# A change to a kernel

A Trainium2 kernel in raw Bass. Each change is traced through the code before it is run; then its result is given, and at the end why.

## The inputs

The reference program's inputs, by name, type and shape:

~~~text
L0_attn_a_x: float32 [8, 256, 128]
L0_attn_a_Wq: float32 [128, 128]
L0_attn_a_bq: float32 [128]
L0_attn_a_Wk: float32 [128, 128]
L0_attn_a_bk: float32 [128]
L0_attn_a_Wv: float32 [128, 128]
L0_attn_a_bv: float32 [128]
L0_attn_a_Wo: float32 [128, 128]
L0_attn_a_bo: float32 [128]
L0_attn_b_Wq: float32 [128, 128]
L0_attn_b_Wk: float32 [128, 128]
L0_attn_b_Wv: float32 [128, 128]
L0_attn_b_Wo: float32 [128, 128]
L0_ffn_ln1_w: float32 [128]
L0_ffn_ln1_b: float32 [128]
L0_ffn_ln2_w: float32 [128]
L0_ffn_ln2_b: float32 [128]
L0_ffn_w_qkv: float32 [128, 384]
L0_ffn_b_qkv: float32 [384]
L0_ffn_w_o: float32 [128, 128]
L0_ffn_b_o: float32 [128]
L0_ffn_w_gate: float32 [128, 8]
L0_ffn_w1: float32 [8, 128, 512]
L0_ffn_b1: float32 [8, 512]
L0_ffn_w2: float32 [8, 512, 128]
L0_ffn_b2: float32 [8, 128]
~~~

## The kernel

This version passes the check below. Parts that the changes do not touch are left out, as marked.

~~~python
import concourse.bass as bass
from concourse import mybir
from contextlib import ExitStack
F32 = mybir.dt.float32
F32R = mybir.dt.float32r
U32 = mybir.dt.uint32
ALU = mybir.AluOpType
ACT = mybir.ActivationFunctionType
AX = mybir.AxisListType
P = 128
D = 128
NB = 8
T = 256
TT = T // P
NT = NB * TT
H = 16
HD = D // H
SL = 32
HG = P // SL
# ... lines 20 to 22 left out
E = 8
FF = 512
FC = FF // P
BLK = 512
NBLK = NB * T // BLK
BT = BLK // P
EPS = 1e-5
SCALE = float(HD) ** -0.5
LAYERS = ["rope", "ffn", "cov", "ffn"]
EXP_SCALE = {"rope": SCALE, "ffn": SCALE, "cov": 1.0 / HD}
KB = 3
ROUND = float(1 << 23)
VB = 4
# ... lines 36 to 41 stand in the diff
LAG = 4
NXG, NW, NGB, NY, NYG = 2, 7, 5, 6, 8
XG = 4
GROUP = [(half * NTL + i, min(XG, NTL - i)) for half in range(2) for i in range(0, NTL, XG)]
NGRP = len(GROUP)
GROUP_OF = {first: q for q, (first, _) in enumerate(GROUP)}
class Event:
    def __init__(self, sem, per):
        self.sem = sem
        self.per = per if isinstance(per, dict) else {k: per for k in LAYERS}
    def after(self, layer, b, k=None):
        per = self.per.get(LAYERS[layer], 0)
        return sum(NB * self.per.get(LAYERS[l], 0) for l in range(layer)) + b * per + (per if k is None else k)
class BlockEvent:
    def __init__(self, sem, per, n=NBLK):
        self.sem = sem
        self.per = per
        self.n = n
    def after(self, ph, j, k=None):
        return (ph * self.n + j) * self.per + (self.per if k is None else k)
def need(eng, event, layer, b, k=None):
    v = event.after(layer, b, k)
    if v > 0:
        eng.wait_ge(event.sem, v)
class Bank:
    def __init__(self):
        self.free = None
    def take(self, eng):
        if self.free is not None:
            need(eng, *self.free)
    def give(self, event, layer, b, k=None):
        self.free = (event, layer, b, k)
class Ring:
# ... lines 75 to 77 left out
        self.place = {}
    def take(self, eng, key):
        i = self.turn % len(self.banks)
        self.turn += 1
        self.place[key] = i
        self.banks[i].take(eng)
        return i
    def give(self, key, event, layer, b, k=None):
        self.banks[self.place[key]].give(event, layer, b, k)
def build(nc, d, out):
    ctx = ExitStack()
    with ctx:
        def sb(name, shape, dt=F32):
            return ctx.enter_context(nc.sbuf_tensor(name, shape, dt))
# ... lines 92 to 95 left out
        def sem(name):
            return ctx.enter_context(nc.semaphore(name))
        def event(name, per):
            return Event(sem(name), per)
        X = sb("X", [P, NB, TT, D])
# ... lines 101 to 117 left out
        iota = sb("iota", [P, E])
# ... lines 119 to 140 left out
        G = sb("G", [P, NGB, FC, P])
# ... lines 142 to 152 left out
        XT = sb("XT", [P, NXG, XG, D])
        XTT = sb("XTT", [P, 2, XG, P])
        Yb = sb("Yb", [P, NY, D])
        Yg = sb("Yg", [P, NYG, D])
        OH = sb("OH", [P, NT, 2, E])
        SH = sb("SH", [P, NT, 2])
        sortc = sb("sortc", [P, 3 * P + E + E * E + NTL])
        below, earlier_groups, ones = (sortc[:, k * P:k * P + P] for k in range(3))
        of_expert = sortc[:, 3 * P:3 * P + E]
        upto = sortc[:, 3 * P + E:3 * P + E + E * E].rearrange("p (e f) -> p e f", e=E)
        tile_no = sortc[:, 3 * P + E + E * E:3 * P + E + E * E + NTL]
        totals = sb("totals", [P, P])
        ntiles = sb("ntiles", [P, 2, E])
# ... lines 166 to 178 stand in the diff
        idx = sb("idx", [P, BT, E], U32)
        gap = sb("gap", [P, BT])
        second = sb("second", [P, BT])
        denom = sb("denom", [P, BT])
        pick = sb("pick", [P, BT, E])
        WE = sb("WE", [P, NT, E])
        WT = sb("WT", [E, 2, BT, P])
# ... lines 186 to 200 left out
        x_in = [sem(f"x_in{k}") for k in range(NXG)]
# ... lines 202 to 204 left out
        scattered = [sem(f"scattered{k}") for k in range(2)]
        zero_set = sem("zero_set")
        zeroed = sem("zeroed")
# ... lines 208 to 229 left out
        scores = event("scores", H)
# ... lines 231 to 241 left out
        ln3_stats = event("ln3_stats", {"ffn": 4})
        u_ready = event("u_ready", {"ffn": 7})
# ... lines 244 to 246 left out
        gate_copied = event("gate_copied", ffn_only)
        folded = BlockEvent(sem("folded"), NFOLD)
# ... lines 249 to 256 stand in the diff
        hid_act = BlockEvent(sem("hid_act"), FC, NAT)
        expert = BlockEvent(sem("expert"), 1, NAT)
        evacuated = BlockEvent(sem("evacuated"), 1, NAT)
        mixed = BlockEvent(sem("mixed"), 2 * TT, NB)
        weT = BlockEvent(sem("weT"), 1)
        weT_copied = BlockEvent(sem("weT_copied"), 1)
        b2mix = BlockEvent(sem("b2mix"), 1)
        b2_added = BlockEvent(sem("b2_added"), 1)
# ... lines 265 to 268 left out
        def act_bank(*key):
            return bankE[:, ring_e.place[key]].rearrange("p k q -> p (k q)")
        def dve_bank(*key):
            return bankR[:, ring_r.place[key]]
        def sequences(ph, s):
            return [(2 * ph + x // NB, x % NB) if 0 <= x < 2 * NB else None for x in range(s - 5, s + 1)]
        STEPS = 2 * NB + 5
# ... lines 276 to 281 stand in the diff
            q = max(q for q, (first, _) in enumerate(GROUP) if first <= at)
            return q, at - GROUP[q][0]
        def own_steps(ph):
            return range(FILL if ph else 0, STEPS - DRAIN)
        ring_e, ring_r = Ring(HG), Ring(3)
        block = ctx.enter_context(nc.Block())
        @block.sync
        def _(sp):
            xin = d["x"].rearrange("b (t p) d -> p b t d", p=P)
            for b in range(NB):
                sp.dma_start(X[:, b], xin[:, b]).then_inc(in_x[b], 16)
            sp.dma_start(w_gate[:], d["w_gate"]).then_inc(in_ffn, 16)
            sp.dma_start(w_qkv["ffn"][:], d["w_qkv_ffn"]).then_inc(in_ffn, 16)
            sp.dma_start(w_o["ffn"][:], d["w_o_ffn"]).then_inc(in_ffn, 16)
            sp.dma_start(b_qkv["ffn"][:], d["b_qkv_ffn"]).then_inc(in_ffn, 16)
            sp.dma_start(b_o["ffn"][:], d["b_o_ffn"]).then_inc(in_ffn, 16)
            sp.dma_start(lncols[:], d["lncols"]).then_inc(in_ffn, 16)
            sp.dma_start(w_qkv["cov"][:], d["w_qkv_cov"]).then_inc(in_cov, 16)
            sp.dma_start(w_o["cov"][:], d["w_o_cov"]).then_inc(in_cov, 16)
            sp.dma_start(w2[:], d["w2"].rearrange("e (c p) d -> p (e c) d", p=P)).then_inc(in_moe, 16)
# ... lines 302 to 311 stand in the diff
                    sp.dma_start(QT[SHIFT:P:SL, kq(layer, b), 2 * half + g, :].bitcast(U32),
                                 MT[HG * g:HG * g + HG, b % 2, half, :].bitcast(U32)).then_inc(shifted[half].sem, 16)
            def load_x(ph, q):
                half, i = divmod(GROUP[q][0], NTL)
                n, k = GROUP[q][1], (ph * NGRP + q) % NXG
# ... lines 317 to 329 stand in the diff
            for ph in range(2):
                for s in range(STEPS):
                    u, t, a, m, n, p = sequences(ph, s)
# ... lines 333 to 349 left out
            for b in range(NB):
                need(sp, mixed, 1, b)
                sp.dma_start(dst[:, b], X[:, b]).then_inc(out_done, 16)
            sp.wait_ge(out_done, NB * 16)
        @block.tensor
        def _(pe):
            mm = nc.tensor.matmul
# ... lines 357 to 359 left out
            def do_scores(layer, b, i):
                if i % 4 == 0:
                    need(pe, shifted[i // 4], layer, b)
                for h in (2 * i, 2 * i + 1):
# ... lines 364 to 368 left out
                    k.then_inc(scores.sem, 1)
# ... lines 370 to 478 left out
            def do_gate(layer, b):
                if LAYERS[layer] == "ffn":
# ... lines 481 to 486 left out
                    ring_r.give(("gate", layer, b), gate_copied, layer, b)
            def do_fold():
                pe.wait_ge(in_ffn, 6 * 16)
                pe.wait_ge(ready_pool, 6)
# ... lines 491 to 497 stand in the diff
                if n:
                    do_zT(*n)
# ... lines 500 to 502 left out
                    do_scores(*a, 1)
                if m:
# ... lines 505 to 512 stand in the diff
                    do_proj(*n)
                if a:
# ... lines 515 to 522 left out
                    do_raw(*m, 2)
                if t:
# ... lines 525 to 530 stand in the diff
                    do_scores(*a, 4)
                if m:
# ... lines 533 to 567 left out
                    do_wo(*t)
                if n and LAYERS[n[0]] == "rope":
# ... lines 570 to 593 stand in the diff
                k.then_inc(x_turned.sem, 1)
                ring_e.give(("x", ph, q), x_copied, ph, q)
            def hidden(ph, at):
# ... lines 597 to 601 left out
                ring_e.take(pe, ("hid", ph, at))
                for c in range(FC):
                    k = mm(act_bank("hid", ph, at)[:, c * P:c * P + P], W1[:, n % NW, c * P:c * P + P],
                           XTT[:, (ph * NGRP + q) % 2, j, :], start=True, stop=True)
                k.then_inc(hid.sem, 1)
                ring_e.give(("hid", ph, at), hid_act, ph, at)
# ... lines 608 to 614 stand in the diff
                for c in range(FC):
                    k = mm(dve_bank("out", ph, at)[:, 0:D], G[:, (ph * NAT + at) % NGB, c, :],
                           w2[:, bass.ds(e * FC + c, 1), :].rearrange("p o d -> p (o d)"),
                           start=(c == 0), stop=(c == FC - 1))
                k.then_inc(expert.sem, 1)
                ring_r.give(("out", ph, at), evacuated, ph, at)
# ... lines 621 to 634 left out
            def drain(ph, i):
# ... lines 636 to 638 left out
                if i == 4:
                    do_gate(layer, NB - 2)
# ... lines 641 to 650 stand in the diff
                    do_b2(ph, (i - 3) // 4 - 1)
            def fill(layer, i):
# ... lines 653 to 664 left out
            def mixture(ph):
# ... lines 666 to 669 left out
                do_weT(ph, 1)
                do_outT(layer, NB - 1)
# ... lines 672 to 677 stand in the diff
                    turn_x(ph, half * NGRP // 2 + 1)
                    for at in range(half * NTL, half * NTL + LEAD):
                        hidden(ph, at)
                    for at in range(half * NTL, half * NTL + NTL):
                        if at % NTL + LEAD < NTL:
# ... lines 683 to 691 left out
            for ph in range(2):
                for s in own_steps(ph):
                    if ph == 0 and s == 8:
                        pe.wait_ge(in_moe, 4 * 16)
# ... lines 696 to 704 stand in the diff
            act.dma_start(w_qkv["rope"][:], d["w_qkv_rope"]).then_inc(in_rope, 16)
            act.dma_start(ident[:], d["ident"]).then_inc(in_rope, 16)
# ... lines 707 to 713 left out
            def do_exp(layer, b, i):
                for h in (2 * i, 2 * i + 1):
                    need(act, scores, layer, b, h + 1)
                    need(act, pv, layer, b, h // HG - 1)
                    nc.scalar.activation(Pr[:, (h // HG) % 2, h % HG],
                                         act_bank("S", layer, b, h).rearrange("p (k q) -> p k q", k=TT), ACT.Exp,
                                         scale=EXP_SCALE[LAYERS[layer]]).then_inc(exped.sem, 1)
            def do_pv(layer, b, half):
# ... lines 722 to 724 left out
                copy(OT[:, half, :], bankO[:, half * T:half * T + T]).then_inc(pv_copied.sem, 1)
            def do_mT(layer, b, half):
# ... lines 727 to 730 left out
                copy(MT[:, b % 2, half, :], act_bank("mT", layer, b, half)[0:2 * HG, 0:T]).then_inc(mT_copied.sem, 1)
# ... lines 732 to 745 left out
            def do_onT(layer, b):
                need(act, onT, layer, b)
                need(act, wo, layer, b, 0)
                copy(OnT[:], act_bank("onT", layer, b)[:, 0:T]).then_inc(onT_copied.sem, 1)
# ... lines 750 to 757 left out
            def step(u, t, a, m, n, p):
                if a:
                    do_exp(*a, 0)
                if n:
                    do_zT(*n)
                if a:
                    do_exp(*a, 1)
                    do_mT(*a, 1)
                if t:
                    do_pv(*t, 1)
                if a:
                    do_exp(*a, 2)
                    do_exp(*a, 3)
                    do_exp(*a, 4)
                if u:
                    do_uT(*u)
                if a:
                    do_exp(*a, 5)
                if n and LAYERS[n[0]] != "rope":
                    do_kT(*n)
                if a:
                    do_pv(*a, 0)
                if m:
                    do_mT(*m, 0)
                if a:
                    do_exp(*a, 6)
                if t:
                    do_onT(*t)
                if n:
                    if LAYERS[n[0]] == "rope":
                        do_kT(*n)
                    else:
                        do_qT(*n)
                if a:
                    do_exp(*a, 7)
                if block_of(u) is not None:
                    do_gate_exp(*block_of(u))
                if n and LAYERS[n[0]] == "rope":
                    do_qT(*n)
# ... lines 797 to 849 left out
            def mixture(ph):
# ... lines 851 to 855 left out
                for half in range(2):
# ... lines 857 to 862 left out
                    for at in range(half * NTL, half * NTL + NTL):
                        if at % NTL + 2 < NTL:
                            hidden(ph, at + 2)
                        if group_at(at) is not None:
                            copy_x(ph, group_at(at))
                        if at % NTL >= LAG:
                            store(ph, at - LAG)
                        drain(ph, at)
                        if ph == 0:
# ... lines 872 to 879 stand in the diff
        def _(dve):
            v = nc.vector
            tt = v.tensor_tensor
# ... lines 883 to 885 left out
            v.tensor_copy(ident_r[:].rearrange("p (x q) -> p x q", x=2),
                          ident[:].unsqueeze(1).broadcast_to([P, 2, P])).then_inc(w_rope, 1)
            v.tensor_copy(w_hi["rope"][:], w_qkv["rope"][:]).then_inc(w_rope, 1)
            dve.wait_ge(w_rope, 2)
            tt(w_lo["rope"][:], w_qkv["rope"][:], as32(w_hi["rope"][:]), ALU.subtract).then_inc(w_rope, 1)
# ... lines 891 to 918 left out
            def do_proj(layer, b):
# ... lines 920 to 923 left out
                for t in range(TT):
# ... lines 925 to 928 left out
                    else:
                        tt(dst, src, b_qkv[kind][:], ALU.add).then_inc(proj_copied.sem, 1)
# ... lines 931 to 940 left out
            def rotate(layer, b, c, x):
# ... lines 942 to 944 left out
                own, table = ((R1, ropeA), (R2, ropeB))[x]
                tt(flat(own[:, c:c + 1]), rope_operands(heads(QKV[:, c:c + 1]))[x], flat(table[:, c:c + 1]),
                   ALU.mult).then_inc(roped.sem, 1)
            def turn(layer, b, part):
                if LAYERS[layer] == "cov":
                    qk, sq = heads(QKV[:, 0:2]), R1[:, 0:2].rearrange("p c t h x -> p (c t h) x")
                    if part == 0:
                        need(dve, proj_copied, layer, b)
                        v.scalar_tensor_tensor(sq, qk, 1.0 / (HD - 1), qk, ALU.mult, ALU.mult).then_inc(squared.sem, 1)
                    else:
                        need(dve, squared, layer, b, 1)
                        v.tensor_reduce(hsq[:], sq, AX.X, ALU.add).then_inc(squared.sem, 1)
            def do_max(layer, b, i):
                for h in (2 * i, 2 * i + 1):
                    need(dve, raw, layer, b, h + 1)
                    v.tensor_reduce(M[:, b % 2, :, h], dve_bank("raw", layer, b, h).rearrange("p (t k) -> p t k", t=TT),
                                    AX.X, ALU.max, negate=True).then_inc(maxed.sem, 1)
            def divide(layer, b):
# ... lines 963 to 970 left out
                for k in range(2):
                    at_k = k * (HD + 1)
                    tt(on[:, :, k], o[:, :, :, at_k:at_k + HD],
                       rd[:, :, k].unsqueeze(3).broadcast_to([P, 2 * TT, HG, HD]), ALU.mult).then_inc(divided.sem, 1)
            def residual(layer, b):
# ... lines 976 to 978 left out
                tt(dst[:, b], dve_bank("wo", layer, b)[:, 0:T].rearrange("p (t d) -> p t d", t=TT), dst[:, b],
                   ALU.add).then_inc(res.sem, 1)
# ... lines 981 to 985 left out
            def do_fold():
                dve.wait_ge(fold, 1)
                tt(b_qkv["ffn"][:].rearrange("p c d -> p (c d)"), dve_bank("fold")[:, 0:3 * D],
                   b_qkv["ffn"][:].rearrange("p c d -> p (c d)"), ALU.add).then_inc(folded.sem, 1)
            def centre_w():
                dve.wait_ge(in_cov, 2 * 16)
                w = w_qkv["cov"][:, 0:2 * D].rearrange("p (h x) -> p h x", x=HD)
                v.tensor_reduce(wmean[:], w, AX.X, ALU.add).then_inc(w_cov, 1)
                dve.wait_ge(w_cov, 1)
                v.tensor_scalar(wmean[:], wmean[:], 1.0 / HD, None, ALU.mult).then_inc(w_cov, 1)
                dve.wait_ge(w_cov, 2)
                tt(w, w, wmean[:].unsqueeze(2).broadcast_to([P, 2 * H, HD]), ALU.subtract).then_inc(w_cov, 1)
            def late(p):
                return p and p[0] == 2 and p[1] >= HB
# ... lines 1000 to 1009 stand in the diff
                if m:
                    do_max(*m, 1)
# ... lines 1012 to 1019 left out
                    turn(*n, 1)
                if t:
# ... lines 1022 to 1027 stand in the diff
                    rotate(*n, 0, 0)
                if m:
                    do_max(*m, 4)
# ... lines 1031 to 1038 left out
                    do_max(*m, 5)
                if rope:
                    rotate(*n, 2, 0)
# ... lines 1042 to 1049 stand in the diff
                    do_max(*m, 6)
                if t:
                    residual(*t)
                    norm3_in(*t)
            def choose(ph, j):
# ... lines 1055 to 1060 left out
                for t in range(BT):
                    v.max(top[:, t, :], lg[:, t, :]).then_inc(gated.sem, 1)
                for t in range(BT):
                    need(dve, gated, ph, j, t + 1)
                    v.max_index(idx[:, t, :], top[:, t, :], lg[:, t, :]).then_inc(gated.sem, 1)
                tt(gap[:], top[:, :, 1], top[:, :, 0], ALU.subtract).then_inc(gated.sem, 1)
            def weigh(ph, j):
                k, we = GAPS, WE[:, j * BT:j * BT + BT, :]
                io = iota[:].unsqueeze(1).broadcast_to([P, BT, E])
                def across(c):
# ... lines 1071 to 1077 stand in the diff
                tt(OH[:, js, 0, :], io, across(idx[:, :, 0]), ALU.is_equal).then_inc(gated.sem, 1)
                tt(OH[:, js, 1, :], io, across(idx[:, :, 1]), ALU.is_equal).then_inc(gated.sem, 1)
                need(dve, gated, ph, j, k + 1)
                v.reciprocal(SH[:, js, 0], denom[:]).then_inc(gated.sem, 1)
                need(dve, gated, ph, j, k + 4)
                tt(SH[:, js, 1], SH[:, js, 0], second[:], ALU.mult).then_inc(gated.sem, 1)
                if ph:
                    need(dve, weT, ph - 1, j)
                tt(we, OH[:, js, 0, :], across(SH[:, js, 0]), ALU.mult).then_inc(gated.sem, 1)
                need(dve, gated, ph, j, k + 5)
# ... lines 1088 to 1130 stand in the diff
                need(dve, u_ready, 2 * ph + 1, 2 * j + 1)
                tt(xt[:, j], dve_bank("b2", ph, j).rearrange("p (t d) -> p t d", t=BT), xt[:, j],
                   ALU.add).then_inc(b2_added.sem, 1)
            def evacuate(ph, at):
# ... lines 1135 to 1138 left out
                v.tensor_copy(Yb[:, n % NY], dve_bank("out", ph, at)[:, 0:D]).then_inc(evacuated.sem, 1)
            def combine(ph, b):
                need(dve, b2_added, ph, b // 2)
                for t in range(TT):
                    for k in range(2):
# ... lines 1144 to 1147 left out
                        v.scalar_tensor_tensor(X[:, b, t, :], Yg[:, n % NYG], SH[:, b * TT + t, k:k + 1], X[:, b, t, :],
                                               ALU.mult, ALU.add).then_inc(mixed.sem, 1)
            def drain(ph, i):
# ... lines 1151 to 1153 left out
                if i == 6:
                    do_gate(layer, NB - 1)
# ... lines 1156 to 1165 stand in the diff
                if i == 4:
                    combine(0, 0)
# ... lines 1168 to 1181 left out
            def mixture(ph):
                layer = 2 * ph + 1
                weigh(ph, 2)
# ... lines 1185 to 1190 stand in the diff
                    evacuate(ph, at)
                    drain(ph, at)
                    if ph == 0:
                        fill(layer + 1, at - NTL)
                    if ph and at - NTL in (9, 13, 17, 21):
                        combine(ph, (at - NTL - 9) // 4)
                if ph:
                    for b in range(HB, NB):
                        combine(ph, b)
            for ph in range(2):
                for s in own_steps(ph):
                    if ph == 0 and s == 6:
                        centre_w()
# ... lines 1204 to 1217 stand in the diff
            g.memset(as32(Kst[:, :, :, SHIFT:SHIFT + 1]), 1.0).then_inc(ready_pool, 1)
            def moments(ev, layer, b, mv, sm, k):
                g.tensor_scalar(sm[:, 0], mv[:, :, 1], EPS, None, ALU.add).then_inc(ev.sem, 1)
# ... lines 1221 to 1223 left out
                g.tensor_scalar(sm[:, 2], sm[:, 1], -1.0, None, ALU.mult).then_inc(ev.sem, 1)
                need(pool, ev, layer, b, k + 3)
                g.tensor_tensor(sm[:, 3], mv[:, :, 0], sm[:, 2], ALU.mult).then_inc(ev.sem, 1)
                need(pool, ev, layer, b, k + 4)
            def normalise(ev, dst, src, sm):
                for t in range(TT):
                    g.tensor_scalar(dst[:, t, :], src[:, t, :], sm[:, 1, t:t + 1], sm[:, 3, t:t + 1],
                                    ALU.mult, ALU.add).then_inc(ev.sem, 1)
            def norm(layer, b):
# ... lines 1233 to 1239 left out
                if kind == "ffn":
                    g.tensor_tensor(sm[:, 4], mv[:, :, 1], sm[:, 1], ALU.mult).then_inc(ev.sem, 1)
                    need(pool, ev, layer, b, 7)
                    g.tensor_tensor(sm[:, 5], sm[:, 4], sm[:, 1], ALU.mult).then_inc(ev.sem, 1)
                    need(pool, ev, layer, b, 8)
                    g.tensor_scalar(sm[:, 6], sm[:, 5], EPS, None, ALU.add).then_inc(ev.sem, 1)
# ... lines 1246 to 1248 left out
                    for t in range(TT):
                        g.tensor_scalar(Z[:, t, :], Y[:, t, :], sm[:, 7, t:t + 1], 1.0,
                                        ALU.mult, ALU.mult).then_inc(ev.sem, 1)
# ... lines 1252 to 1258 left out
                g.tensor_tensor(Zhl[:, b % 2, 1], Z[:], as32(Zhl[:, b % 2, 0]), ALU.subtract).then_inc(ev.sem, 1)
                if kind != "cov":
# ... lines 1261 to 1263 left out
                    g.tensor_tensor(dst, src, b_o[kind][:].unsqueeze(1).broadcast_to([P, TT, D]),
                                    ALU.add).then_inc(ev.sem, 1)
# ... lines 1266 to 1268 left out
            def rotated(layer, b, c):
                need(pool, roped, layer, b, {1: 2, 0: 4, 2: 6}[c])
                r1, r2 = (r[:, c].rearrange("p t h x -> p (t h x)") for r in (R1, R2))
                g.tensor_tensor(r1, r1, r2, ALU.add).then_inc(stacked.sem, 1)
# ... lines 1273 to 1297 left out
            def stack_q(layer, b):
# ... lines 1299 to 1308 left out
                g.tensor_tensor(qs[:, :, 2 * HD:3 * HD], qv, as32(qs[:, :, 0:HD]), ALU.subtract).then_inc(ev.sem, 1)
                if kind == "cov":
                    hq = hsq[:, 0:STH].unsqueeze(2)
                    g.tensor_copy(qs[:, :, 24:26], hq.broadcast_to([P, STH, 2])).then_inc(ev.sem, 1)
                    need(pool, ev, layer, b, k + 3)
                    g.tensor_tensor(qs[:, :, 26:27], hq, as32(qs[:, :, 24:25]), ALU.subtract).then_inc(ev.sem, 1)
# ... lines 1315 to 1331 left out
            def unrope(layer, b):
                if LAYERS[layer] == "rope":
# ... lines 1334 to 1336 left out
                    for x, (dst, table) in enumerate(((O1, ropeA), (O2, ropeB))):
                        g.tensor_tensor(dst[:].rearrange("p t h (u w) -> p (t h) u w", u=2),
                                        on[:, :, :, x].unsqueeze(2).broadcast_to([P, TT * H, 2, HD // 2]),
                                        table[:, 0].rearrange("p t h (u w) -> p (t h) u w", u=2),
                                        ALU.mult).then_inc(unroped.sem, 1)
                    need(pool, unroped, layer, b)
                    g.tensor_tensor(O1[:].rearrange("p t h x -> p (t h x)"), O1[:].rearrange("p t h x -> p (t h x)"),
                                    O2[:].rearrange("p t h x -> p (t h x)"), ALU.add).then_inc(unroped_sum.sem, 1)
            def close(layer, b):
                if LAYERS[layer] == "ffn":
                    ev = u_ready
                    need(pool, ln3_stats, layer, b)
                    moments(ev, layer, b, meanvar3[:, b % 2], lnsmall3, 0)
                    if layer == 3:
                        need(pool, uT, 1, b)
# ... lines 1352 to 1373 stand in the diff
                    n = (ph * NB + b) * 2 * TT + x
                    if ph and half == 0:
                        need(pool, evacuated, ph, NTL + 2 + b * 2 * TT + x)
                    if n >= NYG:
# ... lines 1378 to 1384 stand in the diff
                g.tensor_copy(lnb1[:], lncols[:, 1:2].broadcast_to([P, P])).then_inc(ready_pool, 1)
            def split_ffn():
                pool.wait_ge(fold, 1)
                g.tensor_scalar(w_qkv["ffn"][:], w_qkv["ffn"][:], lncols[:, 0:1], 1.0, ALU.mult, ALU.mult).then_inc(w_ffn, 1)
                pool.wait_ge(w_ffn, 1)
                g.tensor_copy(w_hi["ffn"][:], w_qkv["ffn"][:]).then_inc(w_ffn, 1)
                pool.wait_ge(w_ffn, 2)
                g.tensor_tensor(w_lo["ffn"][:], w_qkv["ffn"][:], as32(w_hi["ffn"][:]), ALU.subtract).then_inc(w_ffn, 1)
            def split_cov():
# ... lines 1394 to 1396 left out
                g.tensor_tensor(w_lo["cov"][:], w_qkv["cov"][:], as32(w_hi["cov"][:]), ALU.subtract).then_inc(w_cov, 1)
# ... lines 1398 to 1403 left out
            def step(u, t, a, m, n, p):
                early = (t and LAYERS[t[0]] == "rope") or (n and LAYERS[n[0]] == "rope") or (3, 0) in (n, p)
                if early and p:
                    norm(*p)
                fetched = p and p[0] == 2 and 0 < p[1] < NB - 1
                if u:
                    close(*u)
                if fetched:
                    gather(0, p[1] + 1, range(0, 1))
                if n:
                    if n == (3, 0):
                        clear_cov()
                    stack_k(*n)
                if fetched:
                    gather(0, p[1] + 1, range(1, 2))
                if t:
                    unrope(*t)
                if n:
                    stack_q(*n)
                    stack_v(*n)
                if fetched:
                    gather(0, p[1] + 1, range(2, 3))
                if p and not early:
                    norm(*p)
                if fetched:
                    gather(0, p[1] + 1, range(3, 4))
            for ph in range(2):
                for s in range(STEPS):
# ... lines 1432 to 1437 stand in the diff
                        split_cov()
                    if ph and s == 0:
                        gather(0, 0)
# ... lines 1441 to 1450 stand in the diff
def kernel(**inputs):
    import numpy as np
# ... lines 1453 to 1502 left out
~~~

## The check

Each version is built for the chip and then run in the instruction-level simulator with its race detector on. The run must end, and the outputs must be finite and agree with the reference within bounds. A version can fail by a data race, a semaphore race, a deadlock, NaN or inf, wrong values, a read of memory that it has not written, or a refusal by the build. The simulator fills memory that was never written with NaN and refuses most reads of bytes that still belong to an earlier tile. The race detector takes semaphore waits and drains, with what follows from them, as order. Queue order serves between TensorE's matmuls and transposes, except in the row-tile case below; on another engine it does not order a compute instruction's write after an earlier compute instruction's read, whatever the distance. It also counts as data races, when nothing orders them, two engines on one PSUM bank and 32-partition quadrant, reads included; two matmuls from different row tiles of one tiling mode into one bank and quadrant; and two Pool instructions in which different Q7 cores both read or both write the same 16 partitions, the cores being counted from each operand's start partition. A wait on an engine's compute instruction covers its earlier compute instructions. Most reads of SBUF or PSUM bytes last written under another tensor's name are refused, padding included.

## Change 1, to the kernel above

~~~diff
--- before.py
+++ after.py
@@ -36,6 +36,8 @@
 NFOLD = 1
 HB = NB // 2
 GROUPS = HB * TT * 2
+BG = GROUPS // 2
+CAP = HB * T
 NTL = (GROUPS * P + E * (P - 1)) // P
 NAT = 2 * NTL
 LEAD = 3
@@ -166,13 +168,20 @@
         upto_n = sb("upto_n", [P, E, E])
         last = sb("last", [P, E])
         first = sb("first", [P, E])
-        rank = sb("rank", [P, GROUPS, E])
+        rank = sb("rank", [P, BG, E])
         place = sb("place", [P, GROUPS])
-        SLOT = sb("SLOT", [P, 2, GROUPS], U32)
+        SLOT_U = sb("SLOT_U", [P, 2, GROUPS], U32)
+        move = sb("move", [P, E])
+        moved = sb("moved", [P, 2, GROUPS])
+        SLOT_Y = sb("SLOT_Y", [P, 2, GROUPS], U32)
+        spare = sb("spare", [P, E])
+        skip = sb("skip", [P, NTL, E])
+        row = sb("row", [P, 2, NTL])
+        ROW = sb("ROW", [P, 2, NTL], U32)
         past = sb("past", [P, NTL, E])
         npast = sb("npast", [P, NTL])
         EID = sb("EID", [P, 2, NTL], U32)
-        sorted_u = [nc.dram_tensor(f"sorted_u{k}", (NTL * P, D), F32).ap() for k in range(2)]
+        sorted_u = [nc.dram_tensor(f"sorted_u{k}", (E * CAP, D), F32).ap() for k in range(2)]
         sorted_y = [nc.dram_tensor(f"sorted_y{k}", (NTL * P, D), F32).ap() for k in range(2)]
         LG = sb("LG", [P, NB, TT, E])
         top = sb("top", [P, BT, E])
@@ -249,8 +258,10 @@
         GAPS = 2 * BT + 1
         gated = BlockEvent(sem("gated"), GAPS + 8)
         gate_exp = BlockEvent(sem("gate_exp"), 1)
-        ranked = BlockEvent(sem("ranked"), 2, 2)
-        sorted_ = BlockEvent(sem("sorted"), 13, 2)
+        ranked = BlockEvent(sem("ranked"), 2)
+        placed = BlockEvent(sem("placed"), 5)
+        TILES_READY = 13
+        sorted_ = BlockEvent(sem("sorted"), TILES_READY + 5, 2)
         x_turned = BlockEvent(sem("x_turned"), 1, NGRP)
         x_copied = BlockEvent(sem("x_copied"), 1, NGRP)
         hid = BlockEvent(sem("hid"), 1, NAT)
@@ -276,6 +287,10 @@
         FILL, DRAIN = 3, 2
         def block_of(u):
             return (u[0] // 2, u[1] // 2) if u and LAYERS[u[0]] == "ffn" and u[1] % 2 else None
+        def of_block(j):
+            return slice((j % 2) * BG * E, (j % 2) * BG * E + BG * E)
+        def of_half_a(u):
+            return block_of(u) is not None and block_of(u)[1] < NBLK // 2
         def group_at(at):
             return GROUP_OF.get(at + XG + 2) if at % NTL + XG + 2 < NTL else None
         def group_of(at):
@@ -302,10 +317,6 @@
             sp.dma_start(b2[:], d["b2"]).then_inc(in_moe, 16)
             sp.dma_start(iota[:], d["iota"]).then_inc(in_moe, 16)
             sp.dma_start(sortc[:], d["sortc"]).then_inc(in_moe, 16)
-            sp.wait_ge(zero_set, 1)
-            for half in range(2):
-                sp.dma_start(sorted_u[half].rearrange("(i p) d -> p i d", p=P),
-                             Yg[:, 0:1, :].broadcast_to([P, NTL, D])).then_inc(zeroed, 16)
             def set_shift(layer, b, half):
                 need(sp, mT_copied, layer, b, half + 1)
                 for g in range(2):
@@ -317,13 +328,14 @@
                 if i == 0:
                     sp.wait_ge(scattered[half], 16 * GROUPS * (ph + 1))
                 need(sp, x_turned, ph, q - NXG)
-                sp.dma_start(XT[:, k, 0:n, :],
-                             sorted_u[half][i * P:(i + n) * P, :].rearrange("(j p) d -> p j d", p=P)).then_inc(x_in[k], 16)
+                for j in range(n):
+                    r = sp.value_load(ROW[0:1, half, i + j:i + j + 1], min_val=0, max_val=E * CAP - P)
+                    sp.dma_start(XT[:, k, j, :], sorted_u[half][bass.ds(r, P), :]).then_inc(x_in[k], 16)
             def load_w(ph, at):
                 half, i = divmod(at, NTL)
                 k = (ph * NAT + at) % NW
                 if i == 0:
-                    need(sp, sorted_, ph, half)
+                    need(sp, sorted_, ph, half, TILES_READY)
                 e = sp.value_load(EID[0:1, half, i:i + 1], min_val=0, max_val=E - 1)
                 need(sp, hid_act, ph, at - NW)
                 sp.dma_start(W1[:, k], d["w1b"][bass.ds(e, 1)].rearrange("o p f -> (o p) f")).then_inc(w1_in[k], 16)
@@ -491,7 +503,7 @@
                 ring_r.take(pe, ("fold",))
                 mm(dve_bank("fold")[:, 0:3 * D], lnb1[:], w_qkv["ffn"][:], start=True, stop=True).then_inc(fold, 1)
                 ring_r.give(("fold",), folded, 0, 0)
-            def step(u, t, a, m, n, p):
+            def step(gone, u, t, a, m, n, p):
                 if a:
                     do_scores(*a, 0)
                     do_raw(*a, 7)
@@ -505,8 +517,8 @@
                     do_raw(*m, 0)
                 if a:
                     do_mT(*a, 1)
-                if a and LAYERS[a[0]] == "ffn" and a[1] == NB - 1:
-                    do_rank(a[0] // 2, 0, 1)
+                if of_half_a(gone):
+                    do_totals(*block_of(gone))
                 if t:
                     do_pv(*t, 3, 1)
                 if n:
@@ -525,6 +537,8 @@
                     do_outT(*t)
                 if m == (0, 0):
                     do_fold()
+                if of_half_a(gone):
+                    do_rank(*block_of(gone))
                 if a:
                     do_pv(*a, 0, 1)
                 if a:
@@ -570,24 +584,29 @@
                     do_qT(*n)
                 if a:
                     do_pv(*a, 2, 1)
-            def do_rank(ph, half, part):
-                own = OH[:, half * HB * TT:(half + 1) * HB * TT].rearrange("p n k e -> p (n k e)")
-                if part == 0:
-                    need(pe, gated, ph, 2 * half + 1)
-                    ring_r.take(pe, ("totals", ph, half))
-                    mm(dve_bank("totals", ph, half)[:, 0:P], own, ones, start=True, stop=True).then_inc(ranked.sem, 1)
-                    ring_r.give(("totals", ph, half), sorted_, ph, half, 1)
+            def do_totals(ph, j):
+                need(pe, gated, ph, j)
+                ring_r.take(pe, ("totals", ph, j))
+                mm(dve_bank("totals", ph, j)[of_block(j), 0:P], OH[:, j * BT:j * BT + BT].rearrange("p n k e -> p (n k e)"),
+                   ones, start=True, stop=True).then_inc(ranked.sem, 1)
+                ring_r.give(("totals", ph, j), placed, ph, j, 1)
+            def do_rank(ph, j):
+                need(pe, placed, ph, j, 1)
+                ring_r.take(pe, ("rank", ph, j))
+                bank, n = dve_bank("rank", ph, j), BG * E
+                known = slice(0, n * (j % 2 + 1))
+                if j % 2:
+                    mm(bank[:, n:n + E], totals[:], of_expert, start=True, stop=True)
+                mm(bank[:, 0:n], below, OH[:, j * BT:j * BT + BT].rearrange("p n k e -> p (n k e)"), start=True, stop=False)
+                mm(bank[:, 0:n], totals[known, :], earlier_groups[known, of_block(j)], start=False,
+                   stop=True).then_inc(ranked.sem, 1)
+                if j % 2:
+                    ring_r.give(("rank", ph, j), sorted_, ph, j // 2, 1)
                 else:
-                    need(pe, sorted_, ph, half, 1)
-                    ring_r.take(pe, ("rank", ph, half))
-                    bank = dve_bank("rank", ph, half)
-                    mm(bank[:, P:P + E], totals[:], of_expert, start=True, stop=True)
-                    mm(bank[:, 0:P], below, own, start=True, stop=False)
-                    mm(bank[:, 0:P], totals[:], earlier_groups, start=False, stop=True).then_inc(ranked.sem, 1)
-                    ring_r.give(("rank", ph, half), sorted_, ph, half, 7)
+                    ring_r.give(("rank", ph, j), placed, ph, j, 2)
             def turn_x(ph, q):
                 x = ph * NGRP + q
-                pe.wait_ge(x_in[x % NXG], 16 * (x // NXG + 1))
+                pe.wait_ge(x_in[x % NXG], 16 * sum(GROUP[y % NGRP][1] for y in range(x % NXG, x + 1, NXG)))
                 ring_e.take(pe, ("x", ph, q))
                 for j in range(GROUP[q][1]):
                     k = turn(act_bank("x", ph, q)[:, j * P:j * P + P], XT[:, x % NXG, j, :], ident[:])
@@ -608,7 +627,7 @@
             def outputs(ph, at):
                 half, i = divmod(at, NTL)
                 if i == 0:
-                    need(pe, sorted_, ph, half)
+                    need(pe, sorted_, ph, half, TILES_READY)
                 e = pe.value_load(EID[0:1, half, i:i + 1], min_val=0, max_val=E - 1)
                 need(pe, hid_act, ph, at)
                 ring_r.take(pe, ("out", ph, at))
@@ -641,10 +660,12 @@
                     do_uT(layer, NB - 1)
                 if i == 6:
                     do_gate(layer, NB - 1)
+                if i == 0:
+                    do_rank(ph, 2)
                 if i == 9:
-                    do_rank(ph, 1, 0)
+                    do_totals(ph, 3)
                 if i == 10:
-                    do_rank(ph, 1, 1)
+                    do_rank(ph, 3)
                 if i in (12, 16):
                     do_weT(ph, i // 4 - 1)
                 if i in (15, 19):
@@ -672,6 +693,7 @@
                 do_b2(ph, 0)
                 do_onT(layer, NB - 1)
                 do_b2(ph, 1)
+                do_totals(ph, 2)
                 do_wo(layer, NB - 1)
                 for half in range(2):
                     turn_x(ph, half * NGRP // 2)
@@ -696,9 +718,7 @@
                     if ph == 0 and s == 3:
                         pe.wait_ge(in_rope2, 4 * 16)
                         pe.wait_ge(ready_pool, 5)
-                    step(*sequences(ph, s))
-                    if s == STEPS - DRAIN - 2:
-                        do_rank(ph, 0, 0)
+                    step(sequences(ph, s - 1)[0], *sequences(ph, s))
                 mixture(ph)
         @block.scalar
         def _(act):
@@ -872,8 +892,15 @@
                             fill(layer + 1, at - NTL)
                 for at in range(NAT - LAG, NAT):
                     store(ph, at)
+            ZN = CAP * E * D // P // 4
+            def zero(half, x):
+                act.wait_ge(zero_set, 1)
+                act.dma_start(sorted_u[half].rearrange("(p i) d -> p (i d)", p=P)[:, x * ZN:x * ZN + ZN],
+                              G[:].rearrange("p n c r -> p (n c r)")[:, 0:ZN]).then_inc(zeroed, 16)
             for ph in range(2):
                 for s in own_steps(ph):
+                    if ph == 0 and 4 <= s < 12:
+                        zero((s - 4) // 4, s % 4)
                     step(*sequences(ph, s))
                 mixture(ph)
         @block.vector
@@ -1000,10 +1027,14 @@
             def step(gone, u, t, a, m, n, p, nxt):
                 if a:
                     do_max(*a, 7)
+                if block_of(gone) is not None:
+                    weigh(*block_of(gone))
                 if a and LAYERS[a[0]] == "ffn" and a[1] == NB - 1:
-                    sort_rows(a[0] // 2, 0)
+                    sort_tiles(a[0] // 2, 0)
                 if m:
                     do_max(*m, 0)
+                if of_half_a(gone):
+                    copy_totals(*block_of(gone))
                 rope = n and LAYERS[n[0]] == "rope"
                 if n:
                     do_proj(*n)
@@ -1022,6 +1053,8 @@
                     divide(*t)
                 if m == (0, 0):
                     do_fold()
+                if of_half_a(gone):
+                    place_rows(*block_of(gone))
                 if m:
                     do_max(*m, 3)
                 if rope:
@@ -1042,8 +1075,6 @@
                     rotate(*n, 2, 1)
                 if u:
                     do_gate(*u)
-                if block_of(gone) is not None:
-                    weigh(*block_of(gone))
                 if block_of(u) is not None:
                     choose(*block_of(u))
                 if m:
@@ -1071,7 +1102,7 @@
                     return c.unsqueeze(2).broadcast_to([P, BT, E])
                 js = slice(j * BT, j * BT + BT)
                 if ph:
-                    need(dve, ranked, ph - 1, j // 2)
+                    need(dve, ranked, ph - 1, j)
                 need(dve, gate_exp, ph, j)
                 v.tensor_scalar(denom[:], second[:], 1.0, None, ALU.add).then_inc(gated.sem, 1)
                 need(dve, gated, ph, j, k)
@@ -1088,43 +1119,69 @@
                 tt(pick[:], OH[:, js, 1, :], across(SH[:, js, 1]), ALU.mult).then_inc(gated.sem, 1)
                 need(dve, gated, ph, j, k + 7)
                 tt(we, we, pick[:], ALU.add).then_inc(gated.sem, 1)
-            def copy_totals(ph, half):
-                need(dve, ranked, ph, half, 1)
-                v.tensor_copy(totals[:], dve_bank("totals", ph, half)[:, 0:P]).then_inc(sorted_.sem, 1)
-            def sort_rows(ph, half):
-                bank = dve_bank("rank", ph, half)
+            def copy_totals(ph, j):
+                need(dve, ranked, ph, j, 1)
+                v.tensor_copy(totals[of_block(j), :], dve_bank("totals", ph, j)[of_block(j), 0:P]).then_inc(placed.sem, 1)
+            def one_hot(first, n):
+                return OH[:, first // 2:(first + n) // 2].rearrange("p n k e -> p (n k) e")
+            def place_rows(ph, j):
+                half, at = j // 2, (j % 2) * BG
+                io = iota[:].unsqueeze(1).broadcast_to([P, BG, E])
+                need(dve, ranked, ph, j)
+                v.scalar_tensor_tensor(rank[:], io, float(CAP), dve_bank("rank", ph, j)[:, 0:BG * E].rearrange(
+                    "p (g e) -> p g e", e=E), ALU.mult, ALU.add).then_inc(placed.sem, 1)
+                need(dve, placed, ph, j, 2)
+                tt(rank[:], rank[:], one_hot(j * BG, BG), ALU.mult).then_inc(placed.sem, 1)
+                need(dve, placed, ph, j, 3)
+                v.tensor_reduce(place[:, at:at + BG], rank[:], AX.X, ALU.add).then_inc(placed.sem, 1)
+                need(dve, placed, ph, j, 4)
+                if ph:
+                    dve.wait_ge(scattered[half], 16 * GROUPS)
+                v.tensor_copy(SLOT_U[:, half, at:at + BG], place[:, at:at + BG]).then_inc(placed.sem, 1)
+            def sort_tiles(ph, half):
+                bank = dve_bank("rank", ph, 2 * half + 1)
                 def done(x):
                     need(dve, sorted_, ph, half, x)
-                need(dve, ranked, ph, half)
                 if ph:
                     need(dve, mixed, ph - 1, HB * half + HB - 1)
-                v.tensor_scalar(ntiles[:, 0], bank[:, P:P + E], 1.0 / P, (P - 1) / (2.0 * P), ALU.mult,
+                v.tensor_scalar(ntiles[:, 0], bank[:, BG * E:BG * E + E], 1.0 / P, (P - 1) / (2.0 * P), ALU.mult,
                                 ALU.add).then_inc(sorted_.sem, 1)
+                done(1)
+                v.tensor_scalar(ntiles[:, 1], ntiles[:, 0], ROUND, ROUND, ALU.add, ALU.subtract).then_inc(sorted_.sem, 1)
                 done(2)
-                v.tensor_scalar(ntiles[:, 1], ntiles[:, 0], ROUND, ROUND, ALU.add, ALU.subtract).then_inc(sorted_.sem, 1)
+                tt(upto_n[:], ntiles[:, 1].unsqueeze(1).broadcast_to([P, E, E]), upto, ALU.mult).then_inc(sorted_.sem, 1)
+                v.tensor_scalar(spare[:], ntiles[:, 1], -float(P), float(CAP), ALU.mult, ALU.add).then_inc(sorted_.sem, 1)
                 done(3)
-                tt(upto_n[:], ntiles[:, 1].unsqueeze(1).broadcast_to([P, E, E]), upto, ALU.mult).then_inc(sorted_.sem, 1)
-                done(4)
                 v.tensor_reduce(last[:], upto_n[:], AX.X, ALU.add).then_inc(sorted_.sem, 1)
                 done(5)
+                tt(past[:], tile_no.unsqueeze(2).broadcast_to([P, NTL, E]),
+                   last[:].unsqueeze(1).broadcast_to([P, NTL, E]), ALU.is_ge).then_inc(sorted_.sem, 1)
                 tt(first[:], last[:], ntiles[:, 1], ALU.subtract).then_inc(sorted_.sem, 1)
                 done(6)
-                v.scalar_tensor_tensor(rank[:], first[:].unsqueeze(1).broadcast_to([P, GROUPS, E]), float(P),
-                                       bank[:, 0:P].rearrange("p (g e) -> p g e", e=E), ALU.mult,
-                                       ALU.add).then_inc(sorted_.sem, 1)
-                done(7)
-                tt(rank[:], rank[:], OH[:, half * HB * TT:(half + 1) * HB * TT].rearrange("p n k e -> p (n k) e"),
-                   ALU.mult).then_inc(sorted_.sem, 1)
+                v.tensor_reduce(npast[:], past[:], AX.X, ALU.add).then_inc(sorted_.sem, 1)
+                tt(skip[:], past[:], spare[:].unsqueeze(1).broadcast_to([P, NTL, E]), ALU.mult).then_inc(sorted_.sem, 1)
                 done(8)
-                v.tensor_reduce(place[:], rank[:], AX.X, ALU.add).then_inc(sorted_.sem, 1)
+                v.tensor_scalar(EID[:, half], npast[:], float(E - 1), None, ALU.min).then_inc(sorted_.sem, 1)
                 done(9)
-                v.tensor_copy(SLOT[:, half], place[:]).then_inc(sorted_.sem, 1)
-                tt(past[:], tile_no.unsqueeze(2).broadcast_to([P, NTL, E]),
-                   last[:].unsqueeze(1).broadcast_to([P, NTL, E]), ALU.is_ge).then_inc(sorted_.sem, 1)
+                v.tensor_reduce(row[:, 0], skip[:], AX.X, ALU.add).then_inc(sorted_.sem, 1)
                 done(11)
-                v.tensor_reduce(npast[:], past[:], AX.X, ALU.add).then_inc(sorted_.sem, 1)
+                v.scalar_tensor_tensor(row[:, 1], tile_no, float(P), row[:, 0], ALU.mult, ALU.add).then_inc(sorted_.sem, 1)
                 done(12)
-                v.tensor_scalar(EID[:, half], npast[:], float(E - 1), None, ALU.min).then_inc(sorted_.sem, 1)
+                v.tensor_scalar(ROW[:, half], row[:, 1], float(E * CAP - P), None, ALU.min).then_inc(sorted_.sem, 1)
+            def place_outputs(ph, half):
+                def done(x):
+                    need(dve, sorted_, ph, half, TILES_READY + x)
+                done(-6)
+                v.scalar_tensor_tensor(move[:], iota[:], -float(CAP // P), first[:], ALU.mult, ALU.add).then_inc(sorted_.sem, 1)
+                done(1)
+                v.scalar_tensor_tensor(skip[:, 0:GROUPS], move[:].unsqueeze(1).broadcast_to([P, GROUPS, E]), float(P),
+                                       one_hot(half * GROUPS, GROUPS), ALU.mult, ALU.mult).then_inc(sorted_.sem, 1)
+                done(2)
+                v.tensor_reduce(moved[:, 0], skip[:, 0:GROUPS], AX.X, ALU.add).then_inc(sorted_.sem, 1)
+                done(3)
+                tt(moved[:, 1], moved[:, 0], place[:], ALU.add).then_inc(sorted_.sem, 1)
+                done(4)
+                v.tensor_copy(SLOT_Y[:, half], moved[:, 1]).then_inc(sorted_.sem, 1)
             xt = X[:].rearrange("p b t d -> p (b t) d").rearrange("p (j t) d -> p j t d", j=NBLK)
             def add_b2(ph, j):
                 need(dve, b2mix, ph, j)
@@ -1156,10 +1213,16 @@
                     choose(ph, 3)
                 if i == 8:
                     weigh(ph, 3)
+                if i == 0:
+                    place_rows(ph, 2)
                 if i == 9:
-                    copy_totals(ph, 1)
+                    copy_totals(ph, 3)
                 if i == 10:
-                    sort_rows(ph, 1)
+                    place_rows(ph, 3)
+                if i == 11:
+                    sort_tiles(ph, 1)
+                if i == 13:
+                    place_outputs(ph, 1)
                 if i in (15, 19):
                     add_b2(ph, (i - 3) // 4 - 1)
             def fill(layer, i):
@@ -1185,6 +1248,8 @@
                 divide(layer, NB - 1)
                 add_b2(ph, 0)
                 add_b2(ph, 1)
+                place_outputs(ph, 0)
+                copy_totals(ph, 2)
                 residual(layer, NB - 1)
                 norm3_in(layer, NB - 1)
                 for at in range(NAT):
@@ -1204,14 +1269,11 @@
                     if ph == 0 and s == 0:
                         norm_in(0, 0)
                     step(sequences(ph, s - 1)[0], *sequences(ph, s), sequences(ph, s + 1)[5])
-                    if s == STEPS - DRAIN - 2:
-                        copy_totals(ph, 0)
                 mixture(ph)
         @block.gpsimd
         def _(pool):
             g = nc.gpsimd
             g.memset(halves[:], -0.5).then_inc(ready_pool, 1)
-            g.memset(Yg[:, 0], 0.0).then_inc(zero_set, 1)
             g.memset(as32(Kst[:]), 0.0).then_inc(ready_pool, 1)
             g.memset(as32(Qst[:]), 0.0).then_inc(ready_pool, 1)
             pool.wait_ge(ready_pool, 2)
@@ -1352,22 +1414,25 @@
                         pool.wait_ge(scattered[b // HB], 16 * GROUPS)
                     normalise(ev, U[:, b], Hs[:, b], lnsmall3)
                     g.tensor_tensor(X[:, b], X[:, b], Hs[:, b], ALU.add).then_inc(ev.sem, 1)
-            def scatter(ph, half):
-                need(pool, sorted_, ph, half, 10)
-                need(pool, u_ready, 2 * ph + 1, HB * half + HB - 1, 6)
+            def scatter(ph, j, part):
+                half = j // 2
+                need(pool, placed, ph, j)
+                need(pool, u_ready, 2 * ph + 1, 2 * j + part, 6)
                 if ph:
                     need(pool, x_turned, ph - 1, (half + 1) * NGRP // 2 - 1)
                 else:
-                    pool.wait_ge(zeroed, 2 * 16)
-                for n in range(GROUPS):
-                    b, t = divmod(half * HB * TT + n // 2, TT)
+                    pool.wait_ge(zeroed, 2 * 4 * 16)
+                for n in range(part * BG // 2, part * BG // 2 + BG // 2):
+                    b, t = divmod(j * BT + n // 2, TT)
+                    at = (j % 2) * BG + n
                     g.indirect_dma_start(sorted_u[half][:, :],
-                                         bass.IndirectOffsetOnAxis(ap=SLOT[:, half, n:n + 1], axis=0),
+                                         bass.IndirectOffsetOnAxis(ap=SLOT_U[:, half, at:at + 1], axis=0),
                                          U[:, b, t, :], None).then_inc(scattered[half], 16)
             def gather(ph, b, parts=range(2 * TT)):
                 half = b // HB
                 if b % HB == 0 and 0 in parts:
                     stored = ph * NAT + NTL * half + NTL
+                    need(pool, sorted_, ph, half)
                     for k in range(NY):
                         pool.wait_ge(y_out[k], 16 * len(range(k, stored, NY)))
                 for x in parts:
@@ -1378,7 +1443,7 @@
                         pool.wait_ge(mixed.sem, n - NYG + 1)
                     at = (b % HB) * 2 * TT + x
                     g.indirect_dma_start(Yg[:, n % NYG], None, sorted_y[half][:, :],
-                                         bass.IndirectOffsetOnAxis(ap=SLOT[:, half, at:at + 1], axis=0)).then_inc(
+                                         bass.IndirectOffsetOnAxis(ap=SLOT_Y[:, half, at:at + 1], axis=0)).then_inc(
                         y_in[n % NYG], 16)
             def prepare_ffn():
                 pool.wait_ge(in_ffn, 6 * 16)
@@ -1432,6 +1497,7 @@
                     if ph == 0 and s == 2:
                         g.tensor_scalar(w_o["rope"][:], w_o["rope"][:], -1.0, None, ALU.mult).then_inc(ready_pool, 1)
                         prepare_ffn()
+                        g.memset(G[:], 0.0).then_inc(zero_set, 1)
                     if ph == 0 and s == 5:
                         split_ffn()
                     if ph == 0 and s == 7:
@@ -1441,10 +1507,21 @@
                     step(*sequences(ph, s))
                     if ph and s == 0:
                         gather(0, 1)
-                    if s == STEPS - DRAIN - 1:
-                        scatter(ph, 0)
+                    if s == 16:
+                        scatter(ph, 0, 0)
+                    if s == 17:
+                        scatter(ph, 0, 1)
+                        need(pool, scores, *sequences(ph, 18)[2], 1)
+                        scatter(ph, 1, 0)
+                    if s == 18:
+                        scatter(ph, 1, 1)
                     if s == STEPS - 1:
-                        scatter(ph, 1)
+                        scatter(ph, 2, 0)
+                        need(pool, evacuated, ph, 5)
+                        scatter(ph, 2, 1)
+                        scatter(ph, 3, 0)
+                        need(pool, evacuated, ph, 14)
+                        scatter(ph, 3, 1)
             for b in range(NB):
                 gather(1, b)
 _OUT = (NB, T, D)
~~~

### Trace

1. The hunks, in the diff's order.
 - Constants: BG=8, CAP=1024. With GROUPS=16, NTL=3064//128=23 and NAT=46.
 - Buffers: `rank` halves; SLOT becomes SLOT_U and SLOT_Y; move, moved, spare, skip, row and ROW are new. `sorted_u` grows to 8192 rows.
 - Events: `ranked` and the new `placed` are per block (NBLK=4); `sorted_` becomes 18 per half, with TILES_READY=13.
 - Helpers: `of_block`, `of_half_a`.
 - SP: zero-fill removed; `load_x` reads ROW and issues one DMA per tile; `load_w` waits 13.
 - PE: `do_totals` and `do_rank` per block, a new x_in count, and calls in step, drain and mixture.
 - ACT: zero-fill from G in 8 DMAs.
 - DVE: `weigh` moves early; `copy_totals`, `place_rows`, `sort_tiles` and `place_outputs` replace `sort_rows`.
 - Pool: G memset, scatter per half block, gather by SLOT_Y.

2. Zero-fill. ZN = 1024*8*128//128//4 = 2048 columns, and G has 5*4*128 = 2560, so the slice fits. Four slices cover 8192 columns, which is 64 rows of 128. Steps 4 to 11 give halves 0,0,0,0,1,1,1,1. Does anything rewrite G while it is read? `hidden` on ACT needs tiles loaded after `scattered`, and the pool's first scatter waits `zeroed, 2 * 4 * 16` = 128 = 8*16. That wait closes it. The G memset comes before `zero` through `zero_set`.

3. Row arithmetic. `place` is e*1024 plus the rank within the expert, at most 8191. For a tile of expert e, row = 128*i + sum over earlier experts of (1024-128*n) = 1024*e + 128*(i-first). Idle tiles clamp at 8064, and 8064+128=8192 is in bounds. All the numbers are integers far below 2^24, so fp32 holds them exactly.

4. x_in counts. The group sizes are 4,4,4,4,4,3 per half. For q=2, k=0 the wait is 16*(4+4)=128, and eight DMAs have been issued by then. q=11 has k=1: 4+4+3+4+4+3=22 tiles, so 352. A later group on the same k waits `x_turned` of q-2, so no later increment can stand in for an earlier one. This closes.

5. ROW. `sp.value_load(ROW...)` in `load_x` has only the `scattered` and `x_turned` waits in front of it, and a scatter now waits `placed`, not `sorted_`. Is ROW written by then? The order would come from a `load_w` earlier on SP (13 increments of `sorted_`). The SP loop body that orders the two calls is left out, so this stays undecided.

6. Matmul operands. `do_totals` writes bank partitions 0:64 or 64:128 from 64 OH columns, so the start partitions are 0 or 64. In `do_rank` with j=1 the first matmul writes columns 64:72. The second starts again over columns 0:64, which by the Trainium skill's PSUM page clears bits and not data, so columns 64:72 survive. The third adds to columns 0:64, whose bits the second set. The result is correct. For j=0 only `totals[0:64]` is read, and `copy_totals` of block 0 has written it before `placed` 1.

7. Timing of these calls. `sequences` gives u=s-5, t=s-4, a=s-3, m=s-2, n=s-1, p=s. `gone` is u of the previous step, x=s-6. For ph=0, b=1 of the ffn is x=9, so block 0 is totalled, ranked and placed at s=15. b=3 is x=11, so block 1 follows at s=17. `sort_tiles` needs `a[1] == NB - 1`, x=15, so s=18.

8. Release of rank banks. Block 0: `ring_r.give(("rank", ph, j), placed, ph, j, 2)`. DVE's first instruction in `place_rows`, in the same step, makes that increment. This closes.
 Block 1: `ring_r.give(("rank", ph, j), sorted_, ph, j // 2, 1)`. The value is (0*2+0)*18+1 = 1, and only the first `tensor_scalar` of `sort_tiles` makes it, in DVE step 18. PE takes the bank in step 17. Can the ring of three wait that long?

9. DVE between the two points. In step 17, m is x=15, (1,7). After `place_rows(0, 1)` DVE runs `do_max(*m, 3)`, `do_max(*m, 4)`, `do_max(*m, 5)` and `do_max(*m, 6)`, heads 6 to 13. Step 18 then begins with `do_max(*a, 7)`, heads 14 and 15 of the same (1,7), before `sort_tiles`. Each head waits `need(dve, raw, layer, b, h + 1)` and reads `dve_bank("raw", layer, b, h)`, a bankR slot looked up under a key of its own. `residual(*t)` also reads a ring_r bank.

10. PE supply. `Ring.take` uses `self.turn % len(self.banks)` with three banks and does not skip a busy bank. When rank takes its bank, the other two can hold at most two heads that DVE has yet to reduce after `place_rows`. The next two takes reuse those two banks once DVE frees them. The third take lands on the rank bank and emits a wait for `sorted_` >= 1. So at most four raw heads, 6 to 9, can be supplied, even if every other ring_r user stays away. Heads 10 to 15 still have to pass before `sort_tiles`. The body of `do_raw` is left out, but `dve_bank` finds a bank only by its key, and `take` is the visible place that sets one.

11. Could another line free the bank sooner? `sorted_` is incremented only in `sort_tiles` and `place_outputs`, and `place_outputs(ph, 0)` runs later still, in the mixture. The engine streams are in program order, so DVE cannot run step 18 early. The suspicion does not close: PE waits for DVE's `sort_tiles`, and DVE waits for raw scores that PE has not issued.

12. Comparison with the removed code. There `do_rank(a[0] // 2, 0, 1)` ran at s=18, the step of `sort_rows`, with only `do_max(*a, 7)` in front of it on DVE, so its bank was held for a short time. The change moves the ranking to s=17 and keeps the sort at s=18. In the drain, rank 3 is taken at i=10 and sorted at i=11, which is a shorter span, but it comes later than the stop at s=17.

13. Remaining places. `totals` 0:64 is rewritten for block 2 after DVE has waited on `ranked` of block 1. The `rank` buffer is rewritten after its reduction was waited on through `placed` 4. SBUF grows by about 1.2 KB. None of these fails first.

14. Weighing. The ROW read is open but possible only, and it lies past the stall. The cycle over the rank bank in ph 0, step 17 follows from fixed ring rotation and program order on every schedule. The forecast is a deadlock between PE and DVE.

Verdict before the run: it deadlocks (chance of passing: 6 in 100).

### Result

The version deadlocked.

~~~text
DeadlockException: Deadlock detected!
simulate(): machine quiescent with 36 timeline(s) still parked — deadlock:
  core 0 I-15854: parked on SemWait { wait: SyncWait { sync_type: semaphore, id: 168, ant_name: Some("pv"), wait_mode: sem_ge_imm, wait_value: Some(58), wait_reg: None }, receive_overhead_ns: 4 }
  core 0 I-166: parked on SemWait { wait: SyncWait { sync_type: semaphore, id: 163, ant_name: Some("mT_copied"), wait_mode: sem_ge_imm, wait_value: Some(31), wait_reg: None }, receive_overhead_ns: 0 }
  core 0 I-19061: parked on SemWait { wait: SyncWait { sync_type: semaphore, id: 160, ant_name: Some("raw"), wait_mode: sem_ge_imm, wait_value: Some(249), wait_reg: None }, receive_overhead_ns: 7 }
  core 0 I-21739: parked on SemWait { wait: SyncWait { sync_type: semaphore, id: 166, ant_name: Some("scores"), wait_mode: sem_ge_imm, wait_value: Some(241), wait_reg: None }, receive_overhead_ns: 8 }
[cut]
~~~

## Trying a fix

Steps 8 to 11 found it. Raw 249 is 15*16+9: `do_max(*m, 4)`, head 8 of (1,7), in DVE step 17. The excerpt is cut and does not show PE's `sorted_` wait. The total's read must move into `place_rows`; the sort can stay.

~~~diff
--- before.py
+++ after.py
@@ -1131,4 +1131,7 @@
                 v.scalar_tensor_tensor(rank[:], io, float(CAP), dve_bank("rank", ph, j)[:, 0:BG * E].rearrange(
                     "p (g e) -> p g e", e=E), ALU.mult, ALU.add).then_inc(placed.sem, 1)
+                if j % 2:
+                    v.tensor_scalar(ntiles[:, 0], dve_bank("rank", ph, j)[:, BG * E:BG * E + E], 1.0 / P,
+                                    (P - 1) / (2.0 * P), ALU.mult, ALU.add).then_inc(sorted_.sem, 1)
                 need(dve, placed, ph, j, 2)
                 tt(rank[:], rank[:], one_hot(j * BG, BG), ALU.mult).then_inc(placed.sem, 1)
@@ -1140,11 +1143,8 @@
                 v.tensor_copy(SLOT_U[:, half, at:at + BG], place[:, at:at + BG]).then_inc(placed.sem, 1)
             def sort_tiles(ph, half):
-                bank = dve_bank("rank", ph, 2 * half + 1)
                 def done(x):
                     need(dve, sorted_, ph, half, x)
                 if ph:
                     need(dve, mixed, ph - 1, HB * half + HB - 1)
-                v.tensor_scalar(ntiles[:, 0], bank[:, BG * E:BG * E + E], 1.0 / P, (P - 1) / (2.0 * P), ALU.mult,
-                                ALU.add).then_inc(sorted_.sem, 1)
                 done(1)
                 v.tensor_scalar(ntiles[:, 1], ntiles[:, 0], ROUND, ROUND, ALU.add, ALU.subtract).then_inc(sorted_.sem, 1)
~~~

Both reads of an odd block's rank bank now stand in `place_rows`, so `sorted_` 1 frees it before the later `do_max` calls. The 18 increments keep their order: `place_outputs(ph, 0)` still precedes `place_rows(ph, 3)`. Earlier readers of `ntiles` were waited on, and no space is added. The main risk is a second fault hidden behind the stall, such as the `ROW` read left open in step 5; a pass is still likelier. Chance of passing: 77 in 100.

The patched version passed the check.

The pass confirms that the odd block's bank, once released in step 17, no longer closes a cycle, and that nothing behind the stall fails the check. It is a cure: no wait is added, the sort stays in step 18, and block 3 takes the same path. It gives up nothing of the change. The patched version was not run on a chip. That `raw` counts 16 a sequence, and that PE waits on `sorted_`, are inferred from the printed lines, since the definition of `raw` and the body of `do_raw` are left out. The try says that the read must move into `place_rows`; the pass shows that this is enough, not that it is the only way to release the bank in time.

## Why change 1 failed

The deciding rule is in the code: `Ring.take` rotates without skipping a busy bank, and each engine's stream is in program order. A bank's release must therefore not wait, directly or through another engine, for the take that returns to that bank or for anything behind that take. Before the change, ranking and `sort_rows` shared a step. A chip would hang too (not run): the waits are real semaphores, and the Trainium skill's page on debugging hangs lists unsatisfiable semaphore waits as a usual cause.

The trace in hindsight. The forecast was right, and by the true cause: steps 8 to 11 decided it. Step 10 gave an upper bound, heads 6 to 9; the run stopped at head 8, inside it. That step rested on the unprinted body of `do_raw`, and the message's `raw` wait supports it. Step 5's doubt about ROW is not decided by the failing run; the patched version keeps the same `load_x` and passes, so the check found no fault there.

To carry over. When a change puts more work between a take from a rotating ring and its release, find the instruction whose increment releases that bank, and count the later takes of the same ring that this instruction waits for, directly or through another engine. If the ring must come back to the held bank for one of them, the engines wait for each other.
